# A change to a kernel

A Trainium2 kernel in raw Bass. Each change is traced through the code before it is run; then its result is given, and at the end why.

## The inputs

From the reference program:

~~~python
kernel_name = 'mk_adaln_d1_jaxref_r4_d2d41f'
~~~

The reference program's inputs, by name, type and shape:

~~~text
L0_attn_X: float32 [4, 512, 512]
L0_attn_W_in: float32 [512, 1536]
L0_attn_b_in: float32 [1536]
L0_attn_W_out: float32 [512, 512]
L0_attn_b_out: float32 [512]
L0_attn_gamma: float32 [512]
L0_attn_beta: float32 [512]
L0_ffn_W_up: float32 [512, 512]
L0_ffn_W_down: float32 [512, 512]
L0_ffn_W_gate: float32 [8, 512]
L0_ffn_W_expert: float32 [512, 512]
L0_c: float32 [4, 512]
L0_wmod: float32 [512, 3072]
~~~

## The kernel

This version passes the check below. Parts that the changes do not touch are left out, as marked.

~~~python
import concourse.bass as bass
from concourse import mybir
from contextlib import ExitStack
P = 128
B, S, D = 4, 512, 512
NT = S // P
NC = D // P
ROT = D // 4
NE = 8
NCOMP = 6
EPS = 1e-5
MIN_GATE = 0.25
IDENTITY_WEIGHT = 0.5
COL_GAMMA, COL_BETA, COL_BQ, COL_C, COL_WG = 0, NC, 2 * NC, 3 * NC, 3 * NC + NC * B
COLS = COL_WG + NC * NE
WK, WV, WQ, WO = range(4)
WUP, WEXP, WDOWN = WK, WV, WQ
KV_BANKS = ((0, 1), (2, 3))
Q_BANKS = (4, 5, 0, 1)
O_BANKS = (2, 3, 4, 5)
U_BANKS = (4, 5)
E_BANKS = (0, 1, 2, 3)
D_BANKS = (4, 5)
T_BANKS = (6, 7)
SMALL_BANK = 7
def build(nc, X, cols, ident, rot, w, wmod, brow, out):
    f32 = mybir.dt.float32
    f32r = mybir.dt.float32r
    ALU = mybir.AluOpType
    ACT = mybir.ActivationFunctionType
    x_rows = X.rearrange("b (t p) d -> (b t) p d", p=P)
    out_rows = out.rearrange("b (t p) d -> (b t) p d", p=P)
    x_batch = X.rearrange("b (t p) d -> b p t d", p=P)
    out_batch = out.rearrange("b (t p) d -> b p t d", p=P)
    ROW_CA, ROW_SA, ROW_GA, ROW_GB = range(4)
    mod_rows = nc.dram_tensor("mod_rows", (4, B, D), f32, kind="Internal").ap()
    ctx = ExitStack()
    with ctx:
        def sb(name, shape, dt=f32):
            return ctx.enter_context(nc.sbuf_tensor(name, shape, dt))
        def sem(name):
            return ctx.enter_context(nc.semaphore(name))
        w_hi = sb("w_hi", [P, 4, NC, D], f32r)
        w_lo = sb("w_lo", [P, 4, NC, D], f32r)
# ... lines 45 to 48 left out
        g_hi = sb("g_hi", [P, NC, S], f32r)
        g_lo = sb("g_lo", [P, NC, S], f32r)
        xs = sb("xs", [P, B * NT * D])
# ... lines 52 to 55 left out
        gate_bc = sb("gate_bc", [P, B * D])
# ... lines 57 to 64 left out
        tmp = sb("tmp", [P, NT, D])
        es = kv[:, :, 0, :]
# ... lines 67 to 107 left out
        ps = ctx.enter_context(nc.psum_tensor("ps", [P, 8, 512], f32))
# ... lines 109 to 115 left out
        w_in = [sem(f"w_in{i}") for i in range(7)]
# ... lines 117 to 125 left out
        mod_ps = sem("mod_ps")
        mod_sb = sem("mod_sb")
        whi_k, whi_v = sem("whi_k"), sem("whi_v")
        whi = sem("whi")
        wlo = sem("wlo")
        wlo_k, wlo_v = sem("wlo_k"), sem("wlo_v")
        ident_in = sem("ident_in")
        g2_s = sem("g2_s")
        gate_out = sem("gate_out")
        lg_t = sem("lg_t")
        lg_ps2 = sem("lg_ps2")
        bc_ps = sem("bc_ps")
        afold = sem("afold")
# ... lines 139 to 152 left out
        q_ps, q_full, q_his, q_los = (sem(n) for n in ("q_ps", "q_full", "q_his", "q_los"))
        o_ps, o_y, x2_s = sem("o_ps"), sem("o_y"), sem("x2_s")
        lg_ps, lg_s, top_s, ex_s, rsum_s = (sem(n) for n in ("lg_ps", "lg_s", "top_s", "ex_s", "rsum_s"))
        lg_sum = sem("lg_sum")
        u_ps, u_his, u_los = (sem(n) for n in ("u_ps", "u_his", "u_los"))
        e_ps, es_s = sem("e_ps"), sem("es_s")
        d_ps, d_y, out_s = sem("d_ps"), sem("d_y"), sem("out_s")
        out_dma = sem("out_dma")
        block = ctx.enter_context(nc.Block())
        FREE_NSQ, FREE_RNM, FREE_ACC, FREE_O, FREE_DY = 4, 2, 1, NT, 4
        def wait(eng, s, v):
            if not (isinstance(v, int) and v <= 0):
                eng.wait_ge(s, v)
        def tok(b, t):
            return bass.ds((b * NT + t) * D, D)
        def x_slot(b):
            return xs[:, b * NT * D:(b + 1) * NT * D]
        def wait_apart(eng, s, v):
            eng.wait_ge(s, v)
            eng.sem_inc(waits_done, 1)
        N_CONST = 3 * 16
        W_ORDER = (WK, WV, WQ, WO, WUP, WEXP, WDOWN)
        w_raw = (stage[:, 0, :], stage[:, 1, :], x_slot(2), stage[:, 0, :], stage[:, 1, :], stage[:, 0, :], stage[:, 1, :])
        @block.sync
        def _(sp):
            sp.dma_start(col[:], cols).then_inc(col_in, 16)
            for k in range(NC):
                sp.dma_start(x_slot(2)[:, k * D:(k + 1) * D], wmod[1][:, k * D:(k + 1) * D]).then_inc(ca_w[k], 16)
# ... lines 181 to 183 left out
            sp.dma_start(x_slot(1), wmod[2]).then_inc(wm_in[2], 16)
            sp.dma_start(gate_bc[:], wmod[4]).then_inc(wm_in[4], 16)
            sp.dma_start(idn[:], ident).then_inc(ident_in, 16)
            sp.wait_ge(mod_ps, 1)
# ... lines 188 to 190 left out
            for k in range(NC):
                for i in range(2):
                    sp.dma_start(w_raw[i][:, k * D:(k + 1) * D], w[i][:, k * D:(k + 1) * D]).then_inc(wkv_in[k][i], 16)
            sp.wait_ge(mod_ps, 5)
            sp.dma_start(w_raw[2], w[2]).then_inc(w_in[2], 16)
            sp.wait_ge(mod_sb, 2)
            sp.dma_start(mod_rows[ROW_CA], rows[:, 0, :]).then_inc(row_out, 16)
# ... lines 198 to 204 left out
            def load_x(b):
                sp.wait_ge(x_in, b * 16)
                sp.dma_start(x_slot(b).rearrange("p (t d) -> p t d", t=NT), x_batch[b]).then_inc(x_in, 16)
            def load_modulation(b):
                sp.wait_ge(h1_s, b * NT)
                sp.dma_start(ca_bc[:], mod_rows[ROW_CA, bass.ds(b, 1), :].to_broadcast([P, D])).then_inc(ca_in, 16)
                sp.dma_start(sa_bc[:], mod_rows[ROW_SA, bass.ds(b, 1), :].to_broadcast([P, D])).then_inc(ca_in, 16)
# ... lines 212 to 216 left out
            sp.wait_ge(wlo_k, NC)
            sp.dma_start(w_raw[3], w[3]).then_inc(w_in[3], 16)
            sp.wait_ge(row_out, 32)
            load_modulation(1)
            sp.wait_ge(wlo, 1)
            load_x(2)
            sp.wait_ge(mod_ps, 6)
            load_x(3)
            sp.wait_ge(wlo_v, NC)
            sp.dma_start(w_raw[4], w[4]).then_inc(w_in[4], 16)
            with sp.Fori(2, B) as b:
                load_modulation(b)
            sp.wait_ge(wlo, 2)
            sp.dma_start(w_raw[5], w[5]).then_inc(w_in[5], 16)
            sp.wait_ge(wlo, 3)
            sp.dma_start(w_raw[6], w[6]).then_inc(w_in[6], 16)
            sp.wait_ge(o_y, B * NT + FREE_O)
            for b in range(B):
                sp.dma_start(gate_bc[:, b * D:(b + 1) * D],
                             mod_rows[ROW_GB, b:b + 1, :].to_broadcast([P, D])).then_inc(gb_in, 16)
            with sp.Fori(0, B * NT) as i:
                sp.wait_ge(out_s, i + 1)
                sp.dma_start(out_rows[bass.ds(i, 1)].rearrange("o p d -> (o p) d"),
                             xs[:, bass.ds(i * D, D)]).then_inc(out_dma, 16)
            sp.wait_ge(out_dma, B * NT * 16)
        @block.gpsimd
        def _(pool):
            def power(dst, src, n, s):
                nc.gpsimd.tensor_tensor(dst, src, expo[:, 0:n], ALU.pow).then_inc(s, 1)
            def rstd_x(g):
                pool.wait_ge(xve_s, g + 1)
                power(xrs[:], xve[:], NT, xrs_s)
            def rstd_h(g, t0, n):
                pool.wait_ge(hve_s, g * NT + t0 + n)
                wait(pool, z_s, g * NT)
                nc.gpsimd.tensor_tensor(hrs[:, t0:t0 + n], hve[:, t0:t0 + n], expo[:, 0:n], ALU.pow).then_inc(hrs_s, n)
            def low_k(k):
                pool.wait_ge(whi_k, k + 1)
                nc.gpsimd.tensor_tensor(w_lo[:, WK, k, :], w_raw[0][:, k * D:(k + 1) * D],
                                        w_hi[:, WK, k, :].bitcast(f32), ALU.subtract).then_inc(wlo_k, 1)
            def weight(b, t):
                pool.wait_ge(nsq_s, (b * NT + t) * 2 + 2 + FREE_NSQ)
                power(rnm[:, t % 2, :], nsq[:, t % 2, :], 2, rnm_s)
                pool.wait_ge(rnm_s, b * NT + t + 1 + FREE_RNM)
                nc.gpsimd.tensor_tensor(wgt[:, t % 2:t % 2 + 1], rnm[:, t % 2, 0:1], rnm[:, t % 2, 1:2],
                                        ALU.mult).then_inc(wgt_s, 1)
            def residual(g, t):
                base = (g * NT + t) * 3
                h = h1[:, t * D:(t + 1) * D]
                pool.wait_ge(z_s, g * NT + t + 1)
                nc.gpsimd.tensor_tensor(h, h, bo_bc[:], ALU.add).then_inc(r_s, 1)
                wait_apart(pool, r_s, base + 1)
                nc.gpsimd.tensor_tensor(h, h, gate_bc[:, bass.ds(g * D, D)], ALU.mult).then_inc(r_s, 1)
                wait_apart(pool, r_s, base + 2)
                nc.gpsimd.tensor_tensor(xs[:, tok(g, t)], xs[:, tok(g, t)], h, ALU.add).then_inc(r_s, 1)
            def attention_out(b, t):
                wait_apart(pool, o_y, b * NT + t + 1 + FREE_O)
                if t == 0:
                    wait_apart(pool, r_s, (b * NT + NT) * 3)
                nc.gpsimd.tensor_tensor(xs[:, tok(b, t)], xs[:, tok(b, t)], tmp[:, t, :], ALU.add).then_inc(x2_s, 1)
            def scale_rows(g, t):
                pool.wait_ge(xn_s, g * NT + t + 1)
                pool.wait_ge(r_s, ((g - 1) * NT + t + 1) * 3)
                if t == 0:
                    pool.wait_ge(ca_in, g * 32)
                nc.gpsimd.tensor_tensor(h1[:, t * D:(t + 1) * D], z[:, t, :], ca_bc[:], ALU.mult).then_inc(scaled_s, 1)
            def attention(b, last):
                weight(b, 0)
                residual(b, 1)
                weight(b, 1)
                residual(b, 2)
                rstd_h(b + 1, 0, NT) if last else rstd_x(b + 1)
                weight(b, 2)
                residual(b, 3)
                weight(b, 3)
                if not last:
                    for t in range(NT):
                        scale_rows(b + 1, t)
                    rstd_h(b + 1, 0, 2)
                    rstd_h(b + 1, 2, 2)
                    residual(b + 1, 0)
                for t in range(NT):
                    attention_out(b, t)
# ... lines 300 to 311 left out
            attention(B - 1, True)
            def ffn_out(b, t):
                n = b * NT + t
                wait_apart(pool, d_y, n * 2 + 2 + FREE_DY)
                nc.gpsimd.tensor_tensor(xs[:, tok(b, t)], xs[:, tok(b, t)], tmp[:, t, :], ALU.add).then_inc(out_s, 1)
            with pool.Fori(0, B - 1) as b:
                rstd_h(b + B + 1, 0, NT)
                for t in range(NT):
                    ffn_out(b, t)
            for t in range(NT):
                ffn_out(B - 1, t)
        @block.scalar
        def _(act):
            def split_hi(i):
                act.wait_ge(w_in[i], 16)
                if i == 4:
                    act.wait_ge(kv_ps, B * NT)
                if i == 6:
                    act.wait_ge(q_ps, B * NC)
                nc.scalar.activation(w_hi[:, W_ORDER[i]].rearrange("p k n -> p (k n)"), w_raw[i], ACT.Copy).then_inc(whi, 1)
            def norm_sums(b, t):
                act.wait_ge(kv_sb, b * NT + t + 1)
                act.wait_ge(rnm_s, b * NT + t - 1 + FREE_RNM)
                for i in range(2):
                    act.wait_ge(nsq_s, (b * NT + t) * 2 + i + FREE_NSQ)
                    nc.scalar.activation(sqj[:], kv[:, t % 2, i, :], ACT.Square,
                                         accum_out=nsq[:, t % 2, i:i + 1]).then_inc(nsq_s, 1)
            def split_hi_k(k):
                act.wait_ge(wkv_in[k][0], 16)
                nc.scalar.activation(w_hi[:, WK, k, :], w_raw[0][:, k * D:(k + 1) * D], ACT.Copy).then_inc(whi_k, 1)
            def normalise_x(g, t0, n):
                act.wait_ge(xnm_s, g + 1)
                wait(act, t_ps, g * NC)
                for t in range(t0, t0 + n):
                    nc.scalar.activation(z[:, t, :], xs[:, tok(g, t)], ACT.Identity, bias=xnm[:, t:t + 1],
                                         scale=xrs[:, t:t + 1]).then_inc(xn_s, 1)
            def normalise(g, t0, n):
                act.wait_ge(hnm_s, g * NT + t0 + n)
                if t0 == 0:
                    wait(act, t_ps, g * NC)
                for t in range(t0, t0 + n):
                    src = h1[:, t * D:(t + 1) * D] if first_ln(g) else xs[:, tok(g_off(g), t)]
                    nc.scalar.activation(z[:, t, :], src, ACT.Identity, bias=hnm[:, t:t + 1],
                                         scale=hrs[:, t:t + 1]).then_inc(z_s, 1)
            def t_evac(g, c, ffn, after_q=False):
                n = g * NC + c
                act.wait_ge(t_ps, n + 1)
                if after_q and c < 2:
                    act.wait_ge(q_los, n - 1)
                else:
                    wait(act, t_los, n - 1)
                if ffn:
                    j = bass.ds((g - B) * NC + c, 1)
                    scale, bias = cb_col[:, j], sb_col[:, j]
                else:
                    scale, bias = col[:, COL_GAMMA + c:COL_GAMMA + c + 1], col[:, COL_BETA + c:COL_BETA + c + 1]
                nc.scalar.activation(full[:, c % 2, :], ps[:, T_BANKS[c % 2], :], ACT.Identity,
                                     bias=bias, scale=scale).then_inc(t_full, 1)
                act.wait_ge(t_full, n + 1)
                nc.scalar.activation(t_hi[:, c, :], full[:, c % 2, :], ACT.Copy).then_inc(t_his, 1)
            def q_evac(b, c):
                n = b * NC + c
                act.wait_ge(q_ps, n + 1)
                if c == 0:
                    act.wait_ge(ab_sb, b + 1)
# ... lines 377 to 381 left out
                                     bias=ab_col[:, c:c + 1], scale=a_col[:, c:c + 1]).then_inc(q_full, 1)
                act.wait_ge(q_full, n + 1)
                nc.scalar.activation(g_hi[:, c, :], full[:, c % 2, :], ACT.Copy).then_inc(q_his, 1)
            def u_evac(b, c):
                act.wait_ge(u_ps, b * NC + c + 1)
                nc.scalar.activation(g_hi[:, c, :], ps[:, U_BANKS[c % 2], :], ACT.Relu).then_inc(u_his, 1)
            def e_evac(b, t):
                act.wait_ge(e_ps, b * NT + t + 1)
                if t == 0:
                    act.wait_ge(rsum_s, b + 1)
                act.wait_ge(d_y, (b * NT + t - 2) * 2 + 1 + FREE_DY)
                nc.scalar.activation(es[:, t % 2, :], ps[:, E_BANKS[t], :], ACT.Copy,
                                     scale=rsum[:, t:t + 1]).then_inc(es_s, 1)
            def attention(b, last):
                state["first"] = not last
                for t in range(NT):
                    if isinstance(b, int) and b == 0 and t == 2:
                        split_hi(3)
                    norm_sums(b, t)
                    if t >= 2:
                        if last:
                            normalise(b + 1, t * 2 - 4, 2)
                        else:
                            normalise_x(b + 1, t * 2 - 4, 2)
                if last:
                    split_hi(4)
                    split_hi(5)
                for c in range(NC):
                    q_evac(b, c)
                if not last:
                    normalise(b + 1, 0, 2)
                    normalise(b + 1, 2, 2)
                for c in range(NC):
                    if c == 0:
                        act.wait_ge(q_ps, b * NC + NC)
                    t_evac(b + 1, c, last, after_q=True)
            state = {"first": True}
            def first_ln(g):
                return state["first"]
            def g_off(g):
                return g - B
# ... lines 423 to 442 left out
            def ffn(b, last):
                act.wait_ge(lg_ps, b + 1)
                nc.scalar.activation(lgt[:], ps[0:2 * NE, SMALL_BANK, :], ACT.Copy).then_inc(lg_t, 1)
                for c in range(NC):
                    u_evac(b, c)
                    if c == 1:
                        act.wait_ge(top_s, b * 5 + 5)
                        nc.scalar.activation(tex[:], tdif[:], ACT.Exp).then_inc(ex_s, 1)
                if not last:
                    normalise(b + B + 1, 0, NT)
                for c in range(NC):
                    if not last:
                        if c == 0:
                            act.wait_ge(e_ps, b * NT + NT)
                        t_evac(b + B + 1, c, True)
                    if c % 2 or last:
                        e_evac(b, c // 2 if not last else c)
                if not last:
                    e_evac(b, 2)
                    e_evac(b, 3)
            state["first"] = False
            with act.Fori(0, B - 1) as b:
                ffn(b, False)
            ffn(B - 1, True)
        @block.vector
        def _(dve):
            v = nc.vector
            def split_lo(i):
                dve.wait_ge(whi, i - 1)
                if i == 4:
                    dve.wait_ge(kv_ps, B * NT)
                r = W_ORDER[i]
                v.tensor_tensor(w_lo[:, r].rearrange("p k n -> p (k n)"), w_raw[i],
                                w_hi[:, r].rearrange("p k n -> p (k n)").bitcast(f32), ALU.subtract).then_inc(wlo, 1)
            def x_stats(g, t0, n):
                if t0 == 0:
                    dve.wait_ge(x_in, g * 16 + 16)
                for t in range(t0, t0 + n):
                    v.bn_stats(xst[:, t, :], xs[:, tok(g, t)]).then_inc(xst_s, 1)
            def x_aggr(g):
                for t in range(NT):
                    wait_apart(dve, xst_s, g * NT + t + 1)
                    v.bn_aggr(xmv[:, t, :], xst[:, t, :]).then_inc(xmv_s, 1)
                dve.wait_ge(xmv_s, g * NT + NT)
                v.tensor_scalar(xve[:], xmv[:, :, 1], EPS, None, ALU.add).then_inc(xve_s, 1)
            def x_shift(g):
                dve.wait_ge(xrs_s, g + 1)
                v.scalar_tensor_tensor(xnm[:], xmv[:, :, 0], -1.0, xrs[:], ALU.mult, ALU.mult).then_inc(xnm_s, 1)
            def h_row(g, t):
                n = g * NT + t
                h = h1[:, t * D:(t + 1) * D]
                if isinstance(g, int) and g == 0:
                    dve.wait_ge(scaled0_s, t + 1)
                    v.tensor_tensor(h, h, ps[:, 3, :], ALU.add).then_inc(h1_s, 1)
                else:
                    dve.wait_ge(scaled_s, n + 1 - NT)
                    v.tensor_tensor(h, h, sa_bc[:], ALU.add).then_inc(h1_s, 1)
            def h_stats(g, t):
                dve.wait_ge(h1_s, g * NT + t + 1)
                v.bn_stats(hst[:, t, :], h1[:, t * D:(t + 1) * D]).then_inc(hst_s, 1)
            def x2_rows(g, t):
                if t == 0:
                    wait_apart(dve, x2_s, (g - B + 1) * NT)
                v.bn_stats(hst[:, t, :], xs[:, tok(g - B, t)]).then_inc(hst_s, 1)
            def h_aggr(g, t0, n):
                for t in range(t0, t0 + n):
                    wait_apart(dve, hst_s, g * NT + t + 1)
                    v.bn_aggr(hmv[:, t, :], hst[:, t, :]).then_inc(hmv_s, 1)
                dve.wait_ge(hmv_s, g * NT + t0 + n)
                v.tensor_scalar(hve[:, t0:t0 + n], hmv[:, t0:t0 + n, 1], EPS, None, ALU.add).then_inc(hve_s, n)
            def h_shift(g, t0, n):
                dve.wait_ge(hrs_s, g * NT + t0 + n)
                v.scalar_tensor_tensor(hnm[:, t0:t0 + n], hmv[:, t0:t0 + n, 0], -1.0, hrs[:, t0:t0 + n],
                                       ALU.mult, ALU.mult).then_inc(hnm_s, n)
            def t_split(g, c):
                dve.wait_ge(t_his, g * NC + c + 1)
                v.tensor_tensor(t_lo[:, c, :], full[:, c % 2, :], t_hi[:, c, :].bitcast(f32),
                                ALU.subtract).then_inc(t_los, 1)
            def kv_rows(b, t):
                n = b * NT + t
                pair = KV_BANKS[t % 2]
                dve.wait_ge(kv_ps, n + 1)
                dve.wait_ge(nsq_s, (n - 1) * 2 + FREE_NSQ)
                v.tensor_tensor(kv[:, t % 2], ps[:, pair[0]:pair[0] + 2, :], bkv_bc[:], ALU.add).then_inc(kv_sb, 1)
            def kv_products(b, t):
                n = b * NT + t
                k, val = kv[:, t % 2, 0, :], kv[:, t % 2, 1, :]
                dve.wait_ge(kv_sb, n + 1)
                v.tensor_tensor(cross[:, 0:ROT], k[:, 0:ROT], val[:, ROT:2 * ROT], ALU.mult).then_inc(kcross, 1)
                v.tensor_tensor(cross[:, ROT:2 * ROT], k[:, ROT:2 * ROT], val[:, 0:ROT], ALU.mult).then_inc(kcross, 1)
                dve.wait_ge(kacc, n + FREE_ACC)
# ... lines 534 to 540 left out
                v.tensor_tensor(prod[:, D:D + 2 * ROT], prod[:, D:D + 2 * ROT], rot_sb[:, t, :],
                                ALU.mult).then_inc(krot, 1)
            def kv_sum(b, t):
                n = b * NT + t
                dve.wait_ge(krot, n * 3 + 3)
                dve.wait_ge(wgt_s, n + 1)
                if t == 0:
                    v.tensor_scalar(acc[:], prod[:], wgt[:, 0:1], None, ALU.mult).then_inc(kacc, 1)
                else:
                    dve.wait_ge(kacc, n + FREE_ACC)
                    v.scalar_tensor_tensor(acc[:], prod[:], wgt[:, t % 2:t % 2 + 1], acc[:],
                                           ALU.mult, ALU.add).then_inc(kacc, 1)
            def a_pairs(b):
                dve.wait_ge(kacc, b * NT + NT + FREE_ACC)
                blocks = acc[:].rearrange("p (g i r) -> p g i r", g=3, i=2)
                v.tensor_tensor(fold[:], blocks[:, 0:3:2, 0, :], blocks[:, 0:3:2, 1, :], ALU.add).then_inc(afold, 1)
                dve.wait_ge(afold, b * 3 + 1)
                v.tensor_tensor(pair[:, 0, :], fold[:, 0, :], fold[:, 1, :], ALU.add).then_inc(afold, 1)
                v.tensor_tensor(pair[:, 1, :], fold[:, 0, :], fold[:, 1, :], ALU.subtract).then_inc(afold, 1)
            def a_evac(b):
                dve.wait_ge(a_ps, b + 1)
                v.tensor_scalar(a_col[:], ps[:, SMALL_BANK, 0:NC], 1.0 - IDENTITY_WEIGHT, IDENTITY_WEIGHT,
                                ALU.mult, ALU.add).then_inc(a_sb, 1)
                dve.wait_ge(a_sb, b + 1)
                v.tensor_tensor(ab_col[:], a_col[:], col[:, COL_BQ:COL_BQ + NC], ALU.mult).then_inc(ab_sb, 1)
            def q_split(b, c):
                dve.wait_ge(q_his, b * NC + c + 1)
                v.tensor_tensor(g_lo[:, c, :], full[:, c % 2, :], g_hi[:, c, :].bitcast(f32),
                                ALU.subtract).then_inc(q_los, 1)
            def o_evac(b, t):
                n = b * NT + t
                dve.wait_ge(o_ps, n + 1)
                v.tensor_tensor(tmp[:, t, :], ps[:, O_BANKS[t], :], gate_bc[:, bass.ds(b * D, D)],
                                ALU.mult).then_inc(o_y, 1)
            def attention(b, last):
                for t in range(NT):
                    kv_rows(b, t)
                    if t > 0:
                        kv_sum(b, t - 1)
                    kv_products(b, t)
                    if t < 2 and not last:
                        x_stats(b + 1, 2 * t, 2)
                        if t == 1:
                            x_aggr(b + 1)
                    elif t < 2:
                        x2_rows(B, 2 * t)
                        x2_rows(B, 2 * t + 1)
                        if t == 1:
                            h_aggr(B, 0, NT)
                    elif t == 2 and last:
                        h_shift(B, 0, NT)
                    elif t == 2:
                        x_shift(b + 1)
                    if isinstance(b, int) and b == 0 and t == 2:
                        split_lo(3)
                kv_sum(b, NT - 1)
                a_pairs(b)
                if last:
                    a_evac(b)
                    q_split(b, 0)
                    q_split(b, 1)
                    split_lo(4)
                    q_split(b, 2)
                    q_split(b, 3)
                    split_lo(5)
                else:
                    dve.wait_ge(ca_in, b * 32 + 32)
                    h_row(b + 1, 0)
                    h_row(b + 1, 1)
                    a_evac(b)
                    h_stats(b + 1, 0)
                    h_stats(b + 1, 1)
                    q_split(b, 0)
                    h_aggr(b + 1, 0, 2)
                    h_row(b + 1, 2)
                    q_split(b, 1)
                    h_shift(b + 1, 0, 2)
                    h_row(b + 1, 3)
                    h_stats(b + 1, 2)
                    q_split(b, 2)
                    h_stats(b + 1, 3)
                    h_aggr(b + 1, 2, 2)
                    q_split(b, 3)
                    h_shift(b + 1, 2, 2)
                for c in range(NC):
                    t_split(b + 1, c)
                for t in range(NT):
                    o_evac(b, t)
# ... lines 629 to 634 left out
            dve.wait_ge(c_exp, 1)
            v.tensor_scalar(sc_t[:, 1, :], sc_t[:, 0, :], 1.0, None, ALU.add).then_inc(c_steps, 1)
            dve.wait_ge(c_steps, 1)
            v.reciprocal(sc_t[:, 2, :], sc_t[:, 1, :]).then_inc(c_steps, 1)
            dve.wait_ge(c_steps, 2)
            v.tensor_tensor(sc[:], sc_t[:, 2, :], col[:, COL_C:COL_C + NC * B], ALU.mult).then_inc(c_steps, 1)
            dve.wait_ge(wg_hi_s, 1)
            v.tensor_tensor(wg_r[:, :, NE:2 * NE], col[:, COL_WG:COLS].rearrange("p (k e) -> p k e", k=NC),
                            wg_r[:, :, 0:NE].bitcast(f32), ALU.subtract).then_inc(c_steps, 1)
            x_stats(0, 0, NT)
            x_aggr(0)
            dve.wait_ge(mod_ps, 1)
            v.tensor_scalar(rows[:, 0, :], ps[0:B, 0, :], 1.0, None, ALU.add).then_inc(mod_sb, 1)
            x_shift(0)
            dve.wait_ge(mod_ps, 2)
            v.tensor_copy(rows[:, 1, :], ps[0:B, 1, :]).then_inc(mod_sb, 1)
            def scale_row0(t):
                dve.wait_ge(bc_ps, 1)
                dve.wait_ge(xn_s, t + 1)
                v.tensor_tensor(h1[:, t * D:(t + 1) * D], z[:, t, :], ps[:, 2, :], ALU.mult).then_inc(scaled0_s, 1)
            scale_row0(0)
            scale_row0(1)
# ... lines 657 to 671 left out
            v.tensor_scalar(cb_col[:].rearrange("p (b c) -> p c b", c=NC),
                            ps[:, 0, 0:NC * B].rearrange("p (c b) -> p c b", c=NC), 1.0, None, ALU.add).then_inc(mod_sb, 1)
            h_shift(0, 2, 2)
            def split_v(k):
                raw, hi = w_raw[1][:, k * D:(k + 1) * D], w_hi[:, WV, k, :]
                dve.wait_ge(wkv_in[k][1], 16)
                v.tensor_copy(hi, raw).then_inc(whi_v, 1)
                dve.wait_ge(whi_v, k + 1)
                v.tensor_tensor(w_lo[:, WV, k, :], raw, hi.bitcast(f32), ALU.subtract).then_inc(wlo_v, 1)
            split_v(0)
            dve.wait_ge(g2_s, 1)
            v.tensor_scalar(sign, ps[0:B, 4:6, :], 0.0, 0.5, ALU.is_ge, ALU.subtract).then_inc(mod_sb, 1)
            dve.wait_ge(mod_sb, 4)
            v.scalar_tensor_tensor(gate_rows, gate_abs, 2 * MIN_GATE, sign, ALU.max, ALU.mult).then_inc(mod_sb, 1)
            t_split(0, 0)
            dve.wait_ge(mod_ps, 6)
            v.tensor_copy(sb_col[:].rearrange("p (b c) -> p c b", c=NC),
                          ps[:, 1, 0:NC * B].rearrange("p (c b) -> p c b", c=NC)).then_inc(mod_sb, 1)
            for c in range(1, NC):
                split_v(c)
                t_split(0, c)
            split_lo(2)
            dve.wait_ge(const_in, N_CONST)
            dve.wait_ge(row_out, 32)
            attention(0, False)
# ... lines 697 to 700 left out
            def routing(b):
                dve.wait_ge(lg_ps2, b + 1)
                v.tensor_copy(lg2[:], ps[:, SMALL_BANK, 0:NT * 2 * NE].rearrange("p (t e) -> p t e", t=NT)).then_inc(lg_s, 1)
                dve.wait_ge(lg_s, b * 2 + 1)
                v.tensor_tensor(lg[:], lg2[:, :, 0:NE], lg2[:, :, NE:2 * NE], ALU.add).then_inc(lg_s, 1)
                wait_apart(dve, lg_s, b * 2 + 2)
                for t in range(NT):
                    v.max(top8[:, t, :], lg[:, t, :]).then_inc(top_s, 1)
                dve.wait_ge(top_s, b * 5 + 4)
                v.tensor_tensor(tdif[:], top8[:, :, 0:2], top8[:, :, 0:1].to_broadcast([P, NT, 2]),
                                ALU.subtract).then_inc(top_s, 1)
            def routing_sum(b):
                dve.wait_ge(ex_s, b + 1)
                v.tensor_tensor(tsum[:], tex[:, :, 0], tex[:, :, 1], ALU.add).then_inc(lg_sum, 1)
                dve.wait_ge(lg_sum, b * 3 + 1)
                v.reciprocal(trec[:], tsum[:]).then_inc(lg_sum, 1)
                dve.wait_ge(lg_sum, b * 3 + 2)
                v.tensor_tensor(trw[:], tex[:], trec[:].rearrange("p (t o) -> p t o", o=1).to_broadcast([P, NT, 2]),
                                ALU.mult).then_inc(lg_sum, 1)
                dve.wait_ge(lg_sum, b * 3 + 3)
                v.tensor_tensor(rsum[:], trw[:, :, 0], trw[:, :, 1], ALU.add).then_inc(rsum_s, 1)
            def u_split(b, c):
                dve.wait_ge(u_his, b * NC + c + 1)
                v.scalar_tensor_tensor(g_lo[:, c, :], ps[:, U_BANKS[c % 2], :], 0.0, g_hi[:, c, :].bitcast(f32),
                                       ALU.max, ALU.subtract).then_inc(u_los, 1)
            def d_evac(b, t, last):
                n = b * NT + t
                y = tmp[:, t, :]
                dve.wait_ge(d_ps, n + 1)
                dve.wait_ge(es_s, n + 1)
                if last:
                    dve.wait_ge(out_s, n - 3)
                v.tensor_tensor(y, ps[:, D_BANKS[t % 2], :], es[:, t % 2, :], ALU.add).then_inc(d_y, 1)
                dve.wait_ge(d_y, n * 2 + 1 + FREE_DY)
                v.tensor_tensor(y, y, gate_bc[:, bass.ds(b * D, D)], ALU.mult).then_inc(d_y, 1)
            def ffn(b, last):
                for c in range(NC):
                    u_split(b, c)
                    if c == 0:
                        routing(b)
                    if not last:
                        x2_rows(b + B + 1, c)
                    if c == 1:
                        routing_sum(b)
                if not last:
                    h_aggr(b + B + 1, 0, NT)
                    h_shift(b + B + 1, 0, NT)
                dve.wait_ge(gb_in, B * 16)
                for c in range(NC):
                    if not last:
                        t_split(b + B + 1, c)
                    if c % 2 or last:
                        d_evac(b, c // 2 if not last else c, last)
                if not last:
                    d_evac(b, 2, last)
                    d_evac(b, 3, last)
            with dve.Fori(0, B - 1) as b:
                ffn(b, False)
            ffn(B - 1, True)
        @block.tensor
        def _(pe):
            mm = nc.tensor.matmul
            def three(dst, l_hi, l_lo, r_hi, r_lo, start, stop):
                mm(dst, l_hi, r_hi, start=start, stop=False)
                mm(dst, l_hi, r_lo, start=False, stop=False)
                return mm(dst, l_lo, r_hi, start=False, stop=stop)
            def mod_row(bank, src, sems):
                for k in range(NC):
                    pe.wait_ge(sems[k % len(sems)], 16)
                    last = mm(ps[0:B, bank, :], sc[:, k * B:(k + 1) * B], src[:, k * D:(k + 1) * D],
                              start=(k == 0), stop=(k == NC - 1))
                last.then_inc(mod_ps, 1)
            def mod_col(bank, src, s):
                pe.wait_ge(s, 16)
                for c in range(NC):
                    for k in range(NC):
                        last = mm(ps[:, bank, c * B:(c + 1) * B], src[:, k * D + c * P:k * D + (c + 1) * P],
                                  sc[:, k * B:(k + 1) * B], start=(k == 0), stop=(k == NC - 1))
                last.then_inc(mod_ps, 1)
            def transposes(g, c):
                if c == 0:
                    pe.wait_ge(z_s, g * NT + NT)
                wait(pe, t_full, g * NC + c - 1)
                for t in range(NT):
                    last = nc.tensor.transpose(ps[:, T_BANKS[c % 2], t * P:(t + 1) * P], z[:, t, c * P:(c + 1) * P], idn[:])
                last.then_inc(t_ps, 1)
# ... lines 787 to 795 left out
                    lo, hi = t_lo[:, k, t * P:(t + 1) * P], t_hi[:, k, t * P:(t + 1) * P]
                    for bank, r, split in zip(banks, (WK, WV), (wlo_k, wlo_v)):
                        if t == 0:
                            pe.wait_ge(split, k + 1)
                        last = three(ps[:, bank, :], hi, lo, w_hi[:, r, k, :], w_lo[:, r, k, :], k == 0, k == NC - 1)
                last.then_inc(kv_ps, 1)
            def feature_chunk(bank, r, c, s):
                for k in range(NC):
                    last = three(ps[:, bank, :], w_hi[:, r, k, c * P:(c + 1) * P], w_lo[:, r, k, c * P:(c + 1) * P],
                                 t_hi[:, k, :], t_lo[:, k, :], k == 0, k == NC - 1)
                last.then_inc(s, 1)
            def a_sums(b):
                pe.wait_ge(afold, b * 3 + 3)
                a = ps[:, SMALL_BANK, :]
                mm(a[:, 0:1], pair[:, 0, :], half[:, 1:2], start=True, stop=True)
                mm(a[:, 1:2], pair[:, 1, :], half[:, 1:2], start=True, stop=True)
                mm(a[:, 2:3], acc[:, 2 * P:3 * P], half[:, 0:1], start=True, stop=True)
                mm(a[:, 3:4], acc[:, 3 * P:4 * P], half[:, 0:1], start=True, stop=True).then_inc(a_ps, 1)
            def attention(b, last):
                for t in range(NT):
                    kv_tile(b, t)
                for c in range(NC):
                    if c == 2:
                        pe.wait_ge(kv_sb, b * NT + 3)
                    if c == 3:
                        a_sums(b)
                    if c == 0:
                        pe.wait_ge(wlo, 1)
                        pe.wait_ge(t_los, b * NC + NC)
                        pe.wait_ge(o_y, b * NT + FREE_O)
                    feature_chunk(Q_BANKS[c], WQ, c, q_ps)
                for c in range(NC):
                    pe.wait_ge(q_los, b * NC + c + 1)
                    for t in range(NT):
                        if c == 0 and t == 0:
                            pe.wait_ge(kv_sb, b * NT + NT)
                            pe.wait_ge(wlo, 2)
                        if c == 0 and t == 3:
                            pe.wait_ge(q_los, b * NC + 2)
                        done = three(ps[:, O_BANKS[t], :], g_hi[:, c, t * P:(t + 1) * P], g_lo[:, c, t * P:(t + 1) * P],
                                     w_hi[:, WO, c, :], w_lo[:, WO, c, :], c == 0, c == NC - 1)
                        if c == NC - 1:
                            done.then_inc(o_ps, 1)
                    if last:
                        if c == 0:
                            transposes(b + 1, 0)
                        if c < NC - 1:
                            transposes(b + 1, c + 1)
                    elif c == 2:
                        transposes(b + 1, 0)
                        transposes(b + 1, 1)
                    elif c == 3:
                        transposes(b + 1, 2)
                        transposes(b + 1, 3)
# ... lines 850 to 868 left out
            def ffn(b, last):
                pe.wait_ge(t_los, (b + B) * NC + NC)
                for k in range(NC):
                    mm(ps[0:2 * NE, SMALL_BANK, :], wg_r[:, k, :], t_hi[:, k, :], start=(k == 0), stop=False)
                    done = mm(ps[0:NE, SMALL_BANK, :], wg_r[:, k, 0:NE], t_lo[:, k, :], start=False, stop=(k == NC - 1))
                done.then_inc(lg_ps, 1)
                pe.wait_ge(wlo, 3)
                for c in range(NC):
                    if c < 2:
                        pe.wait_ge(o_y, B * NT - 1 + c + FREE_O)
                        pe.wait_ge(d_y, (b * NT + c - 2) * 2 + 1 + FREE_DY)
                    else:
                        pe.wait_ge(u_los, b * NC + c - 1)
                    feature_chunk(U_BANKS[c % 2], WUP, c, u_ps)
                    if c == 0:
                        wait_apart(pe, lg_t, b + 1)
                        for t in range(NT):
                            done = nc.tensor.transpose(ps[:, SMALL_BANK, t * 2 * NE:(t + 1) * 2 * NE],
                                                       lgt[:, t * P:(t + 1) * P], idn[0:2 * NE, 0:2 * NE])
                        done.then_inc(lg_ps2, 1)
                pe.wait_ge(wlo, 4)
                for t in range(NT):
                    for k in range(NC):
                        done = three(ps[:, E_BANKS[t], :], t_hi[:, k, t * P:(t + 1) * P], t_lo[:, k, t * P:(t + 1) * P],
                                     w_hi[:, WEXP, k, :], w_lo[:, WEXP, k, :], k == 0, k == NC - 1)
                    done.then_inc(e_ps, 1)
                if not last:
                    pe.wait_ge(lg_s, b * 2 + 1)
                    transposes(b + B + 1, 0)
                    transposes(b + B + 1, 1)
                for t in range(NT):
                    if t < 2:
                        pe.wait_ge(u_los, b * NC + NC)
                        pe.wait_ge(wlo, 5)
                    else:
                        pe.wait_ge(d_y, (b * NT + t - 2) * 2 + 1 + FREE_DY)
                    for k in range(NC):
                        done = three(ps[:, D_BANKS[t % 2], :], g_hi[:, k, t * P:(t + 1) * P], g_lo[:, k, t * P:(t + 1) * P],
                                     w_hi[:, WDOWN, k, :], w_lo[:, WDOWN, k, :], k == 0, k == NC - 1)
                    done.then_inc(d_ps, 1)
                    if t == 0 and not last:
                        transposes(b + B + 1, 2)
                        transposes(b + B + 1, 3)
            with pe.Fori(0, B - 1) as b:
                ffn(b, False)
# ... lines 914 to 919 left out
    def chunks(m):
        return np.ascontiguousarray(m.reshape(NC, P, -1).transpose(1, 0, 2).reshape(P, -1))
    w_in = a["L0_attn_W_in"].reshape(D, 3, D)[:, :, perm]
# ... lines 923 to 941 left out
def kernel(**inputs):
# ... lines 943 to 947 left out
    args = {k: nc.dram_tensor(f"in_{k}", v.shape, mybir.dt.from_np(v.dtype), kind="ExternalInput").ap()
            for k, v in arrays.items()}
    out = nc.dram_tensor("out_0", (B, S, D), mybir.dt.float32, kind="ExternalOutput").ap()
# ... lines 951 to 954 left out
~~~

## The check

Each version is built for the chip and then run in the instruction-level simulator with its race detector on. The run must end, and the outputs must be finite and agree with the reference within bounds. A version can fail by a data race, a semaphore race, a deadlock, NaN or inf, wrong values, a read of memory that it has not written, or a refusal by the build. The simulator fills memory that was never written with NaN and refuses most reads of bytes that still belong to an earlier tile.

## Change 1, to the kernel above

~~~diff
--- before.py
+++ after.py
@@ -129,6 +129,7 @@
         whi = sem("whi")
         wlo = sem("wlo")
         wlo_k, wlo_v = sem("wlo_k"), sem("wlo_v")
+        wlo_out = sem("wlo_out")
         ident_in = sem("ident_in")
         g2_s = sem("g2_s")
         gate_out = sem("gate_out")
@@ -157,6 +158,8 @@
         u_ps, u_his, u_los = (sem(n) for n in ("u_ps", "u_his", "u_los"))
         e_ps, es_s = sem("e_ps"), sem("es_s")
         d_ps, d_y, out_s = sem("d_ps"), sem("d_y"), sem("out_s")
+        eg_s = sem("eg_s")
+        last_out = sem("last_out")
         out_dma = sem("out_dma")
         block = ctx.enter_context(nc.Block())
         FREE_NSQ, FREE_RNM, FREE_ACC, FREE_O, FREE_DY = 4, 2, 1, NT, 4
@@ -171,6 +174,7 @@
             eng.wait_ge(s, v)
             eng.sem_inc(waits_done, 1)
         N_CONST = 3 * 16
+        LAST_PARTS = [(t, slice(0, D)) for t in range(NT - 1)] + [(NT - 1, slice(0, D // 2)), (NT - 1, slice(D // 2, D))]
         W_ORDER = (WK, WV, WQ, WO, WUP, WEXP, WDOWN)
         w_raw = (stage[:, 0, :], stage[:, 1, :], x_slot(2), stage[:, 0, :], stage[:, 1, :], stage[:, 0, :], stage[:, 1, :])
         @block.sync
@@ -226,19 +230,22 @@
             sp.dma_start(w_raw[4], w[4]).then_inc(w_in[4], 16)
             with sp.Fori(2, B) as b:
                 load_modulation(b)
+            sp.wait_ge(wlo_out, NC)
+            sp.dma_start(w_raw[5], w[5]).then_inc(w_in[5], 16)
             sp.wait_ge(wlo, 2)
-            sp.dma_start(w_raw[5], w[5]).then_inc(w_in[5], 16)
-            sp.wait_ge(wlo, 3)
             sp.dma_start(w_raw[6], w[6]).then_inc(w_in[6], 16)
             sp.wait_ge(o_y, B * NT + FREE_O)
             for b in range(B):
                 sp.dma_start(gate_bc[:, b * D:(b + 1) * D],
                              mod_rows[ROW_GB, b:b + 1, :].to_broadcast([P, D])).then_inc(gb_in, 16)
-            with sp.Fori(0, B * NT) as i:
+            with sp.Fori(0, (B - 1) * NT) as i:
                 sp.wait_ge(out_s, i + 1)
                 sp.dma_start(out_rows[bass.ds(i, 1)].rearrange("o p d -> (o p) d"),
                              xs[:, bass.ds(i * D, D)]).then_inc(out_dma, 16)
-            sp.wait_ge(out_dma, B * NT * 16)
+            for i, (t, part) in enumerate(LAST_PARTS):
+                sp.wait_ge(last_out, i + 1)
+                sp.dma_start(out_rows[(B - 1) * NT + t][:, part], xs[:, tok(B - 1, t)][:, part]).then_inc(out_dma, 16)
+            sp.wait_ge(out_dma, ((B - 1) * NT + len(LAST_PARTS)) * 16)
         @block.gpsimd
         def _(pool):
             def power(dst, src, n, s):
@@ -284,8 +291,8 @@
                 weight(b, 0)
                 residual(b, 1)
                 weight(b, 1)
+                rstd_h(b + 1, 0, NT) if last else rstd_x(b + 1)
                 residual(b, 2)
-                rstd_h(b + 1, 0, NT) if last else rstd_x(b + 1)
                 weight(b, 2)
                 residual(b, 3)
                 weight(b, 3)
@@ -318,8 +325,6 @@
                 rstd_h(b + B + 1, 0, NT)
                 for t in range(NT):
                     ffn_out(b, t)
-            for t in range(NT):
-                ffn_out(B - 1, t)
         @block.scalar
         def _(act):
             def split_hi(i):
@@ -385,11 +390,14 @@
             def u_evac(b, c):
                 act.wait_ge(u_ps, b * NC + c + 1)
                 nc.scalar.activation(g_hi[:, c, :], ps[:, U_BANKS[c % 2], :], ACT.Relu).then_inc(u_his, 1)
-            def e_evac(b, t):
+            def e_evac(b, t, last):
                 act.wait_ge(e_ps, b * NT + t + 1)
                 if t == 0:
                     act.wait_ge(rsum_s, b + 1)
-                act.wait_ge(d_y, (b * NT + t - 2) * 2 + 1 + FREE_DY)
+                if last and t >= 2:
+                    act.wait_ge(eg_s, 2 * (t - 2) + 2)
+                else:
+                    act.wait_ge(d_y, (b * NT + t - 2) * 2 + 1 + FREE_DY)
                 nc.scalar.activation(es[:, t % 2, :], ps[:, E_BANKS[t], :], ACT.Copy,
                                      scale=rsum[:, t:t + 1]).then_inc(es_s, 1)
             def attention(b, last):
@@ -456,10 +464,10 @@
                             act.wait_ge(e_ps, b * NT + NT)
                         t_evac(b + B + 1, c, True)
                     if c % 2 or last:
-                        e_evac(b, c // 2 if not last else c)
+                        e_evac(b, c // 2 if not last else c, last)
                 if not last:
-                    e_evac(b, 2)
-                    e_evac(b, 3)
+                    e_evac(b, 2, last)
+                    e_evac(b, 3, last)
             state["first"] = False
             with act.Fori(0, B - 1) as b:
                 ffn(b, False)
@@ -474,6 +482,10 @@
                 r = W_ORDER[i]
                 v.tensor_tensor(w_lo[:, r].rearrange("p k n -> p (k n)"), w_raw[i],
                                 w_hi[:, r].rearrange("p k n -> p (k n)").bitcast(f32), ALU.subtract).then_inc(wlo, 1)
+            def split_lo_out(k):
+                dve.wait_ge(whi, 2)
+                v.tensor_tensor(w_lo[:, WO, k, :], w_raw[3][:, k * D:(k + 1) * D],
+                                w_hi[:, WO, k, :].bitcast(f32), ALU.subtract).then_inc(wlo_out, 1)
             def x_stats(g, t0, n):
                 if t0 == 0:
                     dve.wait_ge(x_in, g * 16 + 16)
@@ -592,7 +604,8 @@
                     elif t == 2:
                         x_shift(b + 1)
                     if isinstance(b, int) and b == 0 and t == 2:
-                        split_lo(3)
+                        split_lo_out(0)
+                        split_lo_out(1)
                 kv_sum(b, NT - 1)
                 a_pairs(b)
                 if last:
@@ -611,9 +624,13 @@
                     h_stats(b + 1, 0)
                     h_stats(b + 1, 1)
                     q_split(b, 0)
+                    if isinstance(b, int) and b == 0:
+                        split_lo_out(2)
                     h_aggr(b + 1, 0, 2)
                     h_row(b + 1, 2)
                     q_split(b, 1)
+                    if isinstance(b, int) and b == 0:
+                        split_lo_out(3)
                     h_shift(b + 1, 0, 2)
                     h_row(b + 1, 3)
                     h_stats(b + 1, 2)
@@ -684,10 +701,12 @@
             dve.wait_ge(mod_sb, 4)
             v.scalar_tensor_tensor(gate_rows, gate_abs, 2 * MIN_GATE, sign, ALU.max, ALU.mult).then_inc(mod_sb, 1)
             t_split(0, 0)
+            split_v(1)
             dve.wait_ge(mod_ps, 6)
             v.tensor_copy(sb_col[:].rearrange("p (b c) -> p c b", c=NC),
                           ps[:, 1, 0:NC * B].rearrange("p (c b) -> p c b", c=NC)).then_inc(mod_sb, 1)
-            for c in range(1, NC):
+            t_split(0, 1)
+            for c in range(2, NC):
                 split_v(c)
                 t_split(0, c)
             split_lo(2)
@@ -723,13 +742,25 @@
                 dve.wait_ge(u_his, b * NC + c + 1)
                 v.scalar_tensor_tensor(g_lo[:, c, :], ps[:, U_BANKS[c % 2], :], 0.0, g_hi[:, c, :].bitcast(f32),
                                        ALU.max, ALU.subtract).then_inc(u_los, 1)
-            def d_evac(b, t, last):
+            def add_experts(t):
+                n = (B - 1) * NT + t
+                e, x = es[:, t % 2, :], xs[:, tok(B - 1, t)]
+                dve.wait_ge(es_s, n + 1)
+                v.tensor_tensor(e, e, gate_bc[:, (B - 1) * D:], ALU.mult).then_inc(eg_s, 1)
+                dve.wait_ge(eg_s, 2 * t + 1)
+                v.tensor_tensor(x, x, e, ALU.add).then_inc(eg_s, 1)
+            def d_evac_last(i):
+                t, part = LAST_PARTS[i]
+                y, x = tmp[:, t, part], xs[:, tok(B - 1, t)][:, part]
+                dve.wait_ge(d_ps, (B - 1) * NT + i + 1)
+                v.tensor_tensor(y, ps[:, D_BANKS[t % 2], part], gate_bc[:, (B - 1) * D:][:, part], ALU.mult).then_inc(d_y, 1)
+                dve.wait_ge(d_y, (B - 1) * NT * 2 + i + 1 + FREE_DY)
+                v.tensor_tensor(x, x, y, ALU.add).then_inc(last_out, 1)
+            def d_evac(b, t):
                 n = b * NT + t
                 y = tmp[:, t, :]
                 dve.wait_ge(d_ps, n + 1)
                 dve.wait_ge(es_s, n + 1)
-                if last:
-                    dve.wait_ge(out_s, n - 3)
                 v.tensor_tensor(y, ps[:, D_BANKS[t % 2], :], es[:, t % 2, :], ALU.add).then_inc(d_y, 1)
                 dve.wait_ge(d_y, n * 2 + 1 + FREE_DY)
                 v.tensor_tensor(y, y, gate_bc[:, bass.ds(b * D, D)], ALU.mult).then_inc(d_y, 1)
@@ -749,11 +780,17 @@
                 for c in range(NC):
                     if not last:
                         t_split(b + B + 1, c)
-                    if c % 2 or last:
-                        d_evac(b, c // 2 if not last else c, last)
+                        if c % 2:
+                            d_evac(b, c // 2)
+                    else:
+                        add_experts(c)
                 if not last:
-                    d_evac(b, 2, last)
-                    d_evac(b, 3, last)
+                    d_evac(b, 2)
+                    d_evac(b, 3)
+                else:
+                    dve.wait_ge(out_s, (B - 1) * NT)
+                    for i in range(len(LAST_PARTS)):
+                        d_evac_last(i)
             with dve.Fori(0, B - 1) as b:
                 ffn(b, False)
             ffn(B - 1, True)
@@ -799,11 +836,12 @@
                             pe.wait_ge(split, k + 1)
                         last = three(ps[:, bank, :], hi, lo, w_hi[:, r, k, :], w_lo[:, r, k, :], k == 0, k == NC - 1)
                 last.then_inc(kv_ps, 1)
-            def feature_chunk(bank, r, c, s):
-                for k in range(NC):
+            def feature_chunk(bank, r, c, s, ks=range(NC)):
+                for k in ks:
                     last = three(ps[:, bank, :], w_hi[:, r, k, c * P:(c + 1) * P], w_lo[:, r, k, c * P:(c + 1) * P],
                                  t_hi[:, k, :], t_lo[:, k, :], k == 0, k == NC - 1)
-                last.then_inc(s, 1)
+                if k == NC - 1:
+                    last.then_inc(s, 1)
             def a_sums(b):
                 pe.wait_ge(afold, b * 3 + 3)
                 a = ps[:, SMALL_BANK, :]
@@ -817,19 +855,22 @@
                 for c in range(NC):
                     if c == 2:
                         pe.wait_ge(kv_sb, b * NT + 3)
-                    if c == 3:
-                        a_sums(b)
                     if c == 0:
                         pe.wait_ge(wlo, 1)
                         pe.wait_ge(t_los, b * NC + NC)
                         pe.wait_ge(o_y, b * NT + FREE_O)
-                    feature_chunk(Q_BANKS[c], WQ, c, q_ps)
+                    if c == 2:
+                        feature_chunk(Q_BANKS[c], WQ, c, q_ps, range(NC - 1))
+                        a_sums(b)
+                        feature_chunk(Q_BANKS[c], WQ, c, q_ps, range(NC - 1, NC))
+                    else:
+                        feature_chunk(Q_BANKS[c], WQ, c, q_ps)
                 for c in range(NC):
                     pe.wait_ge(q_los, b * NC + c + 1)
+                    pe.wait_ge(wlo_out, c + 1)
                     for t in range(NT):
                         if c == 0 and t == 0:
                             pe.wait_ge(kv_sb, b * NT + NT)
-                            pe.wait_ge(wlo, 2)
                         if c == 0 and t == 3:
                             pe.wait_ge(q_los, b * NC + 2)
                         done = three(ps[:, O_BANKS[t], :], g_hi[:, c, t * P:(t + 1) * P], g_lo[:, c, t * P:(t + 1) * P],
@@ -872,7 +913,7 @@
                     mm(ps[0:2 * NE, SMALL_BANK, :], wg_r[:, k, :], t_hi[:, k, :], start=(k == 0), stop=False)
                     done = mm(ps[0:NE, SMALL_BANK, :], wg_r[:, k, 0:NE], t_lo[:, k, :], start=False, stop=(k == NC - 1))
                 done.then_inc(lg_ps, 1)
-                pe.wait_ge(wlo, 3)
+                pe.wait_ge(wlo, 2)
                 for c in range(NC):
                     if c < 2:
                         pe.wait_ge(o_y, B * NT - 1 + c + FREE_O)
@@ -886,7 +927,7 @@
                             done = nc.tensor.transpose(ps[:, SMALL_BANK, t * 2 * NE:(t + 1) * 2 * NE],
                                                        lgt[:, t * P:(t + 1) * P], idn[0:2 * NE, 0:2 * NE])
                         done.then_inc(lg_ps2, 1)
-                pe.wait_ge(wlo, 4)
+                pe.wait_ge(wlo, 3)
                 for t in range(NT):
                     for k in range(NC):
                         done = three(ps[:, E_BANKS[t], :], t_hi[:, k, t * P:(t + 1) * P], t_lo[:, k, t * P:(t + 1) * P],
@@ -896,15 +937,17 @@
                     pe.wait_ge(lg_s, b * 2 + 1)
                     transposes(b + B + 1, 0)
                     transposes(b + B + 1, 1)
-                for t in range(NT):
+                for t, part in LAST_PARTS if last else [(t, slice(0, D)) for t in range(NT)]:
                     if t < 2:
                         pe.wait_ge(u_los, b * NC + NC)
-                        pe.wait_ge(wlo, 5)
+                        pe.wait_ge(wlo, 4)
+                    elif last:
+                        pe.wait_ge(d_y, b * NT * 2 + t - 1 + FREE_DY)
                     else:
                         pe.wait_ge(d_y, (b * NT + t - 2) * 2 + 1 + FREE_DY)
                     for k in range(NC):
-                        done = three(ps[:, D_BANKS[t % 2], :], g_hi[:, k, t * P:(t + 1) * P], g_lo[:, k, t * P:(t + 1) * P],
-                                     w_hi[:, WDOWN, k, :], w_lo[:, WDOWN, k, :], k == 0, k == NC - 1)
+                        done = three(ps[:, D_BANKS[t % 2], part], g_hi[:, k, t * P:(t + 1) * P], g_lo[:, k, t * P:(t + 1) * P],
+                                     w_hi[:, WDOWN, k, part], w_lo[:, WDOWN, k, part], k == 0, k == NC - 1)
                     done.then_inc(d_ps, 1)
                     if t == 0 and not last:
                         transposes(b + B + 1, 2)
~~~

### Trace

1. Hunks in order.
 - New semaphores `wlo_out`, `eg_s`, `last_out`, and the list `LAST_PARTS`: (0, full), (1, full), (2, full), (3, 0:256), (3, 256:512).
 - SP: w[5] waits `wlo_out` NC and w[6] waits `wlo` 2. The output loop covers 12 tiles, then 5 parts follow on `last_out`.
 - Pool: `rstd_*` moves ahead of `residual(b, 2)`, and the `ffn_out(B - 1, t)` loop goes.
 - ACT: `e_evac` waits on `eg_s` when last and t >= 2.
 - DVE: `split_lo(3)` becomes four `split_lo_out(k)`. `split_v(1)` is hoisted. `add_experts` and `d_evac_last` serve the last batch.
 - PE: `feature_chunk` takes `ks`, `a_sums` moves inside chunk 2, `wlo` thresholds drop by one, and the last down projection runs over `LAST_PARTS`.

2. Are the `wlo` thresholds consistent? Increments are now split_lo(2), (4), (5), (6), giving 1, 2, 3, 4. WQ waits 1, WUP waits 2, WEXP waits 3 and WDOWN waits 4. The call of split_lo(6) is in left-out lines. SP overwrites stage 1 with w[6] at `wlo` 2, after split_lo(4) has read it. These agree.

3. Is stage 0 free for w[5]? `split_lo_out(k)` waits `whi` 2, which is split_hi(3), so ACT has read all of w[3]. Four `wlo_out` increments end the DVE reads. PE chunk c waits `wlo_out` c+1. Chunks 2 and 3 of the low half come after `q_split(0, 0)` and `q_split(0, 1)`, which need only `q_his`, and that does not depend on the output projection. No cycle. SP reaches the `wlo_out` wait after `load_modulation(3)`, which waits `h1_s` 12, so the needed DVE work is already past.

4. Could the Pool reorder deadlock? `rstd_x(b + 1)` waits for `x_aggr(b + 1)` in DVE trip t = 1, which needs `wgt_s` for t = 0 only; `weight(b, 0)` is earlier on Pool. For the last batch `rstd_h(4, 0, NT)` waits `z_s` 16 and `hve_s` 20. ACT finishes the 16 normalisations in attention(2), and `h_aggr(B, 0, NT)` sits at DVE t = 1 and needs x2_s 4. `xrs` is overwritten after Pool has seen `z_s` and `nsq_s` of later ACT work. Closed.

5. Does hoisting `split_v(1)` block? It waits `wkv_in[1][1]`, whose load follows that of `wkv_in[0][1]` on SP with no printed wait between. It writes its own WV chunk. `t_split(0, 1)` still follows. The layout of the remaining wmod buffers is left out.

6. Does `a_sums` break chunk 2? First call: k = 0, 1, 2 into bank 0, with start at k = 0 and no increment. Then four matmuls go into bank 7. Second call: k = 3 with stop and `q_ps` + 1. The Trainium skill's PSUM page says `first_mm` clears bits in its own bank only, so bank 0 keeps its sums. `afold` needs only K/V work, which is issued before. Bank 7 was drained before `t_los` b*NC+NC. Closed.

7. Last-batch experts. `d_y` starts at 4 and gains 24 over batches 0 to 2, giving 28. `e_evac` t = 0 waits 25 and t = 1 waits 27, the reads of es slots 0 and 1 by n = 10 and 11. t = 2 waits `eg_s` 2 and t = 3 waits 4, the ends of add_experts(0) and (1). `gate_bc[:, (B - 1) * D:]` is 512 wide and loaded at `gb_in` 64. The add into xs follows `es_s`, which ACT raises after its normalisation of batch 3. Good.

8. Is the xs value read early? add_experts(3) raises `eg_s` to 8 with no DVE wait on 8. d_evac_last(3) reads that tile after several later DVE operations and waits on `d_y` increments issued after it. DVE is strict FIFO, so a later operation's completion increment stands behind the earlier write. A strict detector is a small residual risk. Reuse of tmp is closed by `dve.wait_ge(out_s, (B - 1) * NT)`, 12.

9. Output parts. `last_out` takes 1 to 5, and SP sends part i at i+1. The final wait is (12 + 5) * 16 = 272, the sum of all transfers. Closed.

10. PE down projection, by hand.
 - i = 0: bank 4, after `u_los` 16 and `wlo` 4.
 - i = 1: bank 5, same waits.
 - i = 2: t = 2, `d_y` >= 24 + 2 - 1 + 4 = 29, the multiply of i = 0, so bank 4 is free.
 - i = 3: t = 3, `d_y` >= 30, the multiply of i = 1, so bank 5 is free. It writes columns 0:256 and raises `d_ps` to 16.
 - i = 4: t = 3 again, `d_y` >= 30, already met. It writes columns 256:512 of bank 5 at once.

11. What may DVE do during i = 4? d_evac_last(3) waits `d_ps` >= 12 + 3 + 1 = 16, met when i = 3 ends. It then executes `v.tensor_tensor(y, ps[:, D_BANKS[t % 2], part], ...)`, reading bank 5 columns 0:256 on all partitions. PE is meanwhile issuing the 12 matmuls of i = 4 into the same bank and quadrants. Is there a wait that separates them? PE's only wait for i = 4 is `d_y` 30, while the multiply of i = 3 raises `d_y` to 32. DVE's wait of 16 does not include the second half, which raises 17. No printed line orders the pair.

12. Do disjoint columns save it? The PSUM page states that a TensorE write and a VectorE read in one bank and quadrant collide even at disjoint columns, and that protection must go by bank and quadrant. The bank is 2 KiB, 512 fp32, so both halves lie in bank 5. Elsewhere the printed code drains a D bank before PE writes it again. The i = 4 group lasts 12 matmuls of 256 columns, and DVE has only d_evac_last(2) to finish before it reads, so overlap is likely in time as well.

13. Weighing. Thresholds, expert adds and output DMAs close. No cycle appears, and the arithmetic (x plus gated e plus gated d) is unchanged up to rounding. What remains is the unordered PE write of i = 4 against the DVE read of i = 3 in PSUM bank 5. The forecast is a bank conflict reported as a data race; the chance of passing rests on a detector that compares bytes only.

Verdict before the run: it fails with a data race (chance of passing: 17 in 100).

### Result

The version failed with a data race.

~~~text
PsumBankConflict: PSUM bank conflict (core 0): DVE READ(ps) and the earlier PE WRITE(ps) both use PSUM bank 5, partitions 0-31, and nothing orders them: the earlier instruction is PE instruction #1598 and engine DVE is only synchronized with PE instructions through #1586.
Prior Instruction I-3146 :  PE Matmult out=[dt.float32@ps_set+2816:[[4096, 128], [1, 256]]] in=[dt.float32r@w_hi_set+5888:[[8192, 128], [1, 256]], dt.float32r@g_lo_set+1920:[[2048, 128], [1, 128]]] start_tensor_calc=False stop_tensor_calc=True tile_size=(128, 128) tile_position=(0, 0)  update:S[d_ps]++1
Current Instruction I-2073 : DVE TensorTensor wait:S[d_ps]>=16 out=[dt.float32@tmp_set+1536:[[2048, 128], [1, 256]]] in=[dt.float32@ps_set+2560:[[4096, 128], [1, 256]], dt.float32@gate_bc_set+1536:[[2048, 128], [1, 256]]] op=AluOpType.mult  update:S[d_y]++1
~~~

## Trying a fix

Steps 10 to 12 found it: offset 2816 is bank 5, columns 256:512, written by I-3146; offset 2560 is columns 0:256, read by I-2073 after `d_ps` 16. The second half needs its own bank; bank 6 is idle and keeps the overlap.

~~~diff
--- before.py
+++ after.py
@@ -754,5 +754,6 @@
                 y, x = tmp[:, t, part], xs[:, tok(B - 1, t)][:, part]
                 dve.wait_ge(d_ps, (B - 1) * NT + i + 1)
-                v.tensor_tensor(y, ps[:, D_BANKS[t % 2], part], gate_bc[:, (B - 1) * D:][:, part], ALU.mult).then_inc(d_y, 1)
+                bank = T_BANKS[0] if part.start else D_BANKS[t % 2]
+                v.tensor_tensor(y, ps[:, bank, part], gate_bc[:, (B - 1) * D:][:, part], ALU.mult).then_inc(d_y, 1)
                 dve.wait_ge(d_y, (B - 1) * NT * 2 + i + 1 + FREE_DY)
                 v.tensor_tensor(x, x, y, ALU.add).then_inc(last_out, 1)
@@ -947,5 +948,6 @@
                         pe.wait_ge(d_y, (b * NT + t - 2) * 2 + 1 + FREE_DY)
                     for k in range(NC):
-                        done = three(ps[:, D_BANKS[t % 2], part], g_hi[:, k, t * P:(t + 1) * P], g_lo[:, k, t * P:(t + 1) * P],
+                        bank = T_BANKS[0] if part.start else D_BANKS[t % 2]
+                        done = three(ps[:, bank, part], g_hi[:, k, t * P:(t + 1) * P], g_lo[:, k, t * P:(t + 1) * P],
                                      w_hi[:, WDOWN, k, part], w_lo[:, WDOWN, k, part], k == 0, k == NC - 1)
                     done.then_inc(d_ps, 1)
~~~

Only the part starting at column 256 moves, on both engines, to bank 6. Its last transpose was drained before `t_los` reached 32, which PE awaits on entering the last `ffn`; no printed line reuses the bank there. Semaphore counts stay the same. The remaining risk is the tail that the conflict hid, chiefly the xs add of `d_evac_last(3)` behind `add_experts(3)` without an `eg_s` 8 wait; later `d_y` waits should cover it. Chance of passing: 90 in 100.

The patched version passed the check.

The pass confirms that moving the 256:512 half to bank 6 on both engines removes the conflict, and that the lines behind it run clean in the simulator; the patched version was not run on a chip. The patch cures the fault and adds no wait, so PE may still fill the second half while DVE drains the first. PE's `d_y` 30 wait stays before that half, already met and now unneeded for its bank.

## Why change 1 failed

The rule that decides the case comes from the Trainium skill's PSUM page: accesses by two engines must be ordered by bank and quadrant, even where their columns are disjoint. Before the change each D bank took a whole tile, and PE refilled it for tile t + 2 only after the `d_y` increment of the add that had read tile t. Splitting tile 3 put two fills into one bank with no such wait between them.

The PSUM page measured such overlaps on trn2 as `PSUM_COLLISION` with wrong read data, so on a chip the failing version could report that error and read wrong data when the two overlap. This kernel on a chip: not run.

The trace in hindsight. The forecast of the failure was right. Steps 10 to 12 decided it, and they hold: PE's only wait before the second half is already met, DVE's wait counts the first half alone, and the rule goes by bank.

The result settles step 13's question whether the detector compares only bytes: it goes by bank. Step 8's doubt, the xs read with no wait on `eg_s` 8, is settled for the simulator by the patched version, which keeps those lines and passes. Steps 2 and 5 leaned partly on left-out lines, the call of `split_lo(6)` and the remaining wmod buffers; neither bore on the outcome.

To carry over. When a PSUM tile's work is split into column parts so that one engine drains a part while PE fills the next, check that the parts lie in different banks, or that a wait keeps the drain of one part and the fill of the other apart: PE waits for the drain before it writes the second part, or the draining engine waits until both parts are written.
